# A change to a kernel

A Trainium2 kernel in Tile. Each change is traced through the code before it is run; then its result is given, and at the end why.

## The inputs

From the reference program:

~~~python
kernel_name = 'mk_xattn_ffn_d2_seqx_r8_b64c0d'
~~~

The reference program's inputs, by name, type and shape:

~~~text
x: float32 [16, 128, 256]
fside_S2_0: float32 [128]
ctx_2048: float32 [16, 128, 256]
L0_xattn_k: float32 [16, 256]
L0_ffn_W: float32 [256, 256]
L0_ffn_bias: float32 [256]
L0_ffn_rw1: float32 [64, 256]
L0_ffn_rb1: float32 [64]
L0_ffn_rw2: float32 [32, 64]
L0_ffn_rb2: float32 [32]
L0_ffn_A: float32 [16, 16, 256]
L0_ffn_B: float32 [16, 256, 16]
L0_ffn_gates: float32 [16]
L1_xattn_wq: float32 [256, 256]
L1_xattn_bq: float32 [256]
L1_xattn_wkv: float32 [512, 256]
L1_xattn_bkv: float32 [512]
L1_xattn_wp: float32 [256, 256]
L1_xattn_bp: float32 [256]
L1_ffn_router_w: float32 [32, 256]
L1_ffn_expert_bias: float32 [32]
L1_ffn_gate_w: float32 [32, 128, 256]
L1_ffn_up_w: float32 [32, 128, 256]
L1_ffn_down_w: float32 [32, 256, 128]
L1_ffn_shared_gate_w: float32 [128, 256]
L1_ffn_shared_up_w: float32 [128, 256]
L1_ffn_shared_down_w: float32 [256, 128]
~~~

## The kernel

This version passes the check below. Parts that the changes do not touch are left out, as marked.

~~~python
from contextlib import ExitStack
import concourse.bass as bass
import concourse.tile as tile
from concourse import mybir
from concourse.masks import make_identity
from concourse._compat import with_exitstack
F32 = mybir.dt.float32
U32 = mybir.dt.uint32
I32 = mybir.dt.int32
ET = mybir.EngineType
AF = mybir.ActivationFunctionType
ALU = mybir.AluOpType
AX = mybir.AxisListType
P = 128
B = 16
S = 128
# ... lines 17 to 19 left out
NF = S // NH
G = 4
NG = B // G
GT = G * S
# ... lines 24 to 26 left out
HW = 32
E1, TOPK, HID = 32, 4, 128
T = B * S
LATE = B - G
# ... lines 31 to 35 left out
ZB = 4
XW = D + 2
NO_ROW = 2 * T * TOPK
EPS = 1e-5
ROUND = 12582912.0
# ... lines 41 to 46 stand in the diff
        self.stages, self.engine, self.table = [], None, None
    def op(self, engine, ns):
        if self.t is None:
            return
        begin = self.t if engine == self.engine else self.t + self.HOP
        end = self.free_at[engine] = max(begin, self.free_at.get(engine, 0)) + ns
        if engine != "GP":
            self.t, self.engine = end, engine
# ... lines 55 to 59 left out
    def mark(self, *event, t=None):
        self.events[event] = self.t if t is None else t
    def take(self, tag, tile):
        if self.t is not None:
            done = self.banks[tag][1]
            self.open[id(tile)] = (done, len(done), tile)
            done.append(None)
    def done(self, tile):
        done, k, _ = self.open.pop(id(tile))
        done[k] = self.t
    def when(self, need):
        if isinstance(need, str):
            tag, _, n = need.partition("*")
            bufs, done = self.banks[tag]
            slots = [len(done) + i - bufs for i in range(int(n or 1))]
            times = [0 if k < 0 else done[k] if k < len(done) else None for k in slots]
            return None if None in times else max(times)
# ... lines 77 to 98 stand in the diff
            self.t = None
class Timed:
    def __init__(self, engine, key, order):
        self.engine, self.key, self.order = engine, key, order
    def __getattr__(self, name):
        call = getattr(self.engine, name)
        def told(*args, **kw):
            ins = call(*args, **kw)
            if self.order.t is not None:
                self.order.op(self.key, self.length(name, args, kw))
            return ins
        return told
    def length(self, name, args, kw):
# ... lines 112 to 121 left out
        if self.key == "PE":
# ... lines 123 to 127 left out
        if self.key == "A":
            scaled = any(not isinstance(kw.get(k, 0), (int, float)) for k in ("scale", "bias"))
            f = self.order.function(args[2].name) if name == "activation" else 0
            return f + 210 + 0.76 * n + (150 if scaled else 0)
        if self.key == "GP":
# ... lines 133 to 140 left out
def kernel_body(
# ... lines 142 to 156 left out
    wq,
# ... lines 158 to 161 left out
    wp,
# ... lines 163 to 167 left out
):
    nc = tc.nc
    order = Order()
    mark, done = order.mark, order.done
    V, A, PE, GP = [
        Timed(eng, key, order)
        for eng, key in ((nc.vector, "V"), (nc.scalar, "A"), (nc.tensor, "PE"), (nc.gpsimd, "GP"))
# ... lines 175 to 177 left out
    def open_psum(name, **banks):
# ... lines 179 to 182 left out
        order.banks = {tag: (bufs, []) for tag, bufs in banks.items()}
    def bank(tag, name):
        tile = psum["tiles"].tile([P, 512], F32, tag=tag, name=name, bufs=psum["banks"][tag])
        order.take(tag, tile)
# ... lines 187 to 190 left out
        return bank("b", name)
    def ps_c(name):
        return bank("c", name)
    open_psum("ps_conv", a=4, b=2, c=2)
# ... lines 195 to 201 stand in the diff
    ident = keep.tile([P, P], F32, name="ident")
    make_identity(nc, ident)
    flipped = keep.tile([P, P], F32, name="flipped")
    GP.memset(flipped, 0.0)
# ... lines 206 to 238 left out
    def layernorm_stats(src, n, pool, name, own=""):
        mv = pool.tile([P, n, 2], F32, tag=f"ln_mv{own}", bufs=1 if own != "" else 2, name=f"mv_{name}")
        for j in range(n):
            st = pool.tile([P, 6], F32, tag="ln_st", name=f"st_{name}_{j}", bufs=4)
            V.bn_stats(st, src[:, j, :])
            V.bn_aggr(mv[:, j, :], st)
# ... lines 245 to 250 left out
        for _ in range(3):
# ... lines 252 to 256 left out
    def normalize(dst, src, n, rs, nb):
        for j in range(n):
            A.activation(
                dst[:, j, :], src[:, j, :], AF.Identity, bias=nb[:, j : j + 1], scale=rs[:, j : j + 1]
            )
    def layernorm(dst, src, n, pool, name):
        rs, nb = layernorm_stats(src, n, pool, name)
        normalize(dst, src, n, rs, nb)
    def transpose_two(dst, src, j0, name, copy=None, bank=ps_b):
        pt = bank(f"pt_{name}_{j0}")
        ptv = pt.rearrange("p (j c s) -> p j c s", j=2, c=NC2)
        for j in range(2):
            for c in range(NC2):
                PE.transpose(ptv[:, j, c, :], src[:, j0 + j, c * P : (c + 1) * P], ident)
        (copy or evacuate)(dst[:, :, j0 : j0 + 2, :].rearrange("p c j s -> p j c s"), ptv)
    def transpose_pair(dst, src, name):
        for j0 in range(0, src.shape[1], 2):
            transpose_two(dst, src, j0, name)
    def quantize(dst, src, n, pool, name, own=""):
        am = pool.tile([P, n], F32, tag=f"q_am{own}", bufs=1 if own != "" else 2, name=f"am_{name}")
        V.tensor_reduce(am, src, AX.X, ALU.max, apply_absolute_value=True)
# ... lines 278 to 281 left out
        for j in range(n):
            V.tensor_scalar(dst[:, j, :], src[:, j, :], rs[:, j : j + 1], ROUND, ALU.mult, ALU.add)
        return sc
    def unquantize(dst, n, sc):
        for j in range(n):
            V.tensor_scalar(
                dst[:, j, :], dst[:, j, :], ROUND, sc[:, j : j + 1], ALU.subtract, ALU.mult
# ... lines 289 to 291 left out
    x1 = [keep.tile([P, G, D], F32, name=f"x1_{g}") for g in range(NG)]
    rows_i = keep.tile([P, B, TOPK], I32, name="rows_i")
    hit = keep.tile([P, B, E1], F32, name="hit")
    before = keep.tile([P, LATE + 1, E1], F32, name="before")
    V.memset(before[:, 0, :], 0.0)
    before_late = keep.tile([P, B - LATE + 1, E1], F32, name="before_late")
# ... lines 298 to 302 left out
    result_u = keep.tile([P, B, TOPK], U32, name="result_u")
    GP.iota(result_u, pattern=[[P * TOPK, B], [1, TOPK]], base=0, channel_multiplier=TOPK)
    mid_pool = tc.tile_pool(name="mid", bufs=1)
    mid = mid_pool.__enter__()
    kTs = [mid.tile([P, NC2, 2, GT], F32, name=f"kT_{i}") for i in range(2)]
    vas = [mid.tile([P, G, HEADS, HW], F32, name=f"va_{i}") for i in range(2)]
    cT = mid.tile([P, NC2, B, S], F32, name="cT")
# ... lines 310 to 312 left out
    with tc.tile_pool(name="conv", bufs=1) as cp:
        xs = []
        for g in range(NG):
            t = cp.tile([P, G, D], F32, name=f"xs_{g}")
            nc.sync.dma_start(t, x[g * G : (g + 1) * G].rearrange("b s d -> s b d"))
            xs.append(t)
        HB = B // 2
        for hf in range(2):
            cols = slice(hf * HB * S, (hf + 1) * HB * S)
            A.dma_start(cTf[:, :, cols], ctxT[:, cols].rearrange("(c p) t -> p c t", p=P))
        tt = cp.tile([P, NF, D], F32, name="tt")
        row = kpad.shape[1]
        for f in range(0, NF, 2):
            tr = cp.tile([P, 2, D], F32, tag="tr", name=f"tr_{f}", bufs=3)
            nc.sync.dma_start(tr, bass.AP(kpad.tensor, f * row, [[1, P], [row, 2], [1, D]]))
            pt = ps_c(f"ptt_{f}")
            PE.matmul(pt, flipped, tr.rearrange("p f l -> p (f l)"), start=True, stop=True)
            evacuate(tt[:, f : f + 2, :].rearrange("p f l -> p (f l)"), pt)
        skip_bc = cp.tile([P, S], F32, name="skip_bc")
        A.dma_start(skip_bc, skip.partition_broadcast(P))
        def load(src, shape, name, pool=mid, eng=None):
            t = pool.tile(shape, F32, name=name)
            (eng or nc.sync).dma_start(t, src)
# ... lines 336 to 349 left out
        bq_sb = load(bq, [P, NC2], "bq_sb")
# ... lines 351 to 357 left out
        kq = mid.tile([P, 2], F32, name="kq")
        V.tensor_scalar(kq[:, 1:2], odd, 0.25 / DH, None, ALU.mult)
        V.tensor_scalar(kq[:, 0:1], kq[:, 1:2], -1.0, 0.25, ALU.mult, ALU.add)
        bkq = mid.tile([P, NC2, 2], F32, name="bkq")
        for i in range(2):
            V.tensor_scalar(bkq[:, :, i], bk_sb, kq[:, i : i + 1], None, ALU.mult)
        zero = cp.tile([P, 2 * XW], F32, name="zero")
        GP.memset(zero, 0.0)
        for e in range(E1):
            rows = xs_dram[e * T : e * T + ZB * P]
            nc.sync.dma_start(
                rows.rearrange("(m p n) d -> p m (n d)", p=P, n=2),
# ... lines 370 to 372 left out
        vT = cp.tile([P, NC2, B, S], F32, name="vT")
        for g in range(NG):
# ... lines 375 to 377 left out
        oT = cp.tile([P, NC2, B, S], F32, name="oT")
        cube = [P, HB, NH, NH]
        for hf in range(2):
            bs = slice(hf * HB, (hf + 1) * HB)
            for f in range(NF):
                ch = slice(f * NH, (f + 1) * NH)
                kv = []
                for c in range(NC2):
                    t = cp.tile([P, 512], F32, tag=f"kv{c}", name=f"kv{c}_{hf}_{f}", bufs=3)
# ... lines 387 to 392 left out
                    kv.append(t)
                y = [ps_a(f"y{c}_{hf}_{f}") for c in range(NC2)]
# ... lines 395 to 397 left out
                for c in range(NC2):
                    pr = cp.tile([P, 512], F32, tag="pr", name=f"pr{c}_{hf}_{f}", bufs=3)
# ... lines 400 to 407 left out
            for c in range(NC2):
                flat = [P, HB, S]
                t1 = cp.tile(flat, F32, tag="sk1", name=f"sk1_{hf}_{c}", bufs=1)
                GP.tensor_tensor(t1, vT[:, c, bs, :], cT[:, c, bs, :], ALU.mult)
                GP.tensor_tensor(t1, t1, skip_bc.unsqueeze(1).to_broadcast(flat), ALU.mult)
                sk = cp.tile([P, HB * NF], F32, tag="sk", name=f"sk_{hf}_{c}", bufs=2)
# ... lines 414 to 416 left out
                t2 = cp.tile([P, HB * NF, NH], F32, tag="sk2", name=f"sk2_{hf}_{c}", bufs=1)
# ... lines 418 to 425 left out
            for b0 in range(hf * HB, (hf + 1) * HB, 2):
                po = ps_b(f"po_{b0}")
                pov = po.rearrange("p (j c l) -> p j c l", j=2, c=NC2)
                for j in range(2):
                    for c in range(NC2):
                        PE.transpose(pov[:, j, c, :], oT[:, c, b0 + j, :], ident)
                g, j0 = divmod(b0, G)
                V.tensor_tensor(
                    x1[g][:, j0 : j0 + 2, :],
                    xs[g][:, j0 : j0 + 2, :],
                    po.rearrange("p (j d) -> p j d", j=2),
# ... lines 437 to 440 left out
    def apart(ins, group, done):
        tc.declare_no_dep(ins, group=group, reason="disjoint rows")
        tc.add_to_no_dep_group(group, ins)
        done.append(ins)
    def after(ins, done):
        for d in done:
            tc.add_manual_dep(ins, d.name, sync_dep, reason="rows of all")
    at_pool = tc.tile_pool(name="at", bufs=2, reuse_waits="tile")
    gw = at_pool.__enter__()
    rt_pool = tc.tile_pool(name="rt", bufs=2, side="right", reuse_waits="tile")
    rt = rt_pool.__enter__()
# ... lines 452 to 458 left out
    acc = x1
    open_psum("ps_groups", s=3, b=2, v=1, c=2)
    def onehot(dst, idx, n, name):
        V.tensor_tensor(
            dst,
# ... lines 464 to 467 left out
    def top8(src, name, pool, own=""):
        n = src.shape[1]
        mx = pool.tile([P, n, 8], F32, tag=f"mx{own}", bufs=1 if own != "" else 2, name=f"mx_{name}")
        ix = pool.tile([P, n, 8], U32, tag=f"ix{own}", bufs=1 if own != "" else 2, name=f"ix_{name}")
        for j in range(n):
            V.max(mx[:, j, :], src[:, j, :])
            V.max_index(ix[:, j, :], mx[:, j, :], src[:, j, :])
        ixf = pool.tile([P, n, 8], F32, tag=f"ixf{own}", bufs=1 if own != "" else 2, name=f"ixf_{name}")
# ... lines 476 to 495 stand in the diff
            sc = quantize(wd, w, NC2, gw, nm, "w")
            unquantize(wd, NC2, sc)
            yield from turned(wdT[nm], wd, 0, nm)
            mark(nm)
# ... lines 500 to 529 stand in the diff
                bv_bc.rearrange("p (h d) -> p h d", d=DH),
                ALU.add,
            )
            done(pv)
        mark("k", t4)
    def prepare(g):
# ... lines 536 to 565 stand in the diff
        done(pl)
# ... lines 567 to 576 stand in the diff
        c2 = tile([P, G], "c2")
        V.tensor_tensor(c2, e2, c1, ALU.mult)
        co = tile(small, "co")
        oh = tile(small, "oh0")
        onehot(co, ixf[:, :, 0], E0, "co")
        V.tensor_tensor(co, co, c1.unsqueeze(2).to_broadcast(small), ALU.mult)
        onehot(oh, ixf[:, :, 1], E0, "oh")
        V.tensor_tensor(oh, oh, c2.unsqueeze(2).to_broadcast(small), ALU.mult)
# ... lines 585 to 591 stand in the diff
                    PE.matmul(
                        pas[j0][:, j * D : (j + 1) * D], xT[:, c, j0 + j, :], at_sb[:, c, :],
# ... lines 594 to 600 stand in the diff
                co[:, j0 : j0 + 2, :].unsqueeze(3).to_broadcast([P, 2, E0, R0]), ALU.mult,
# ... lines 602 to 608 stand in the diff
                for c in range(NC2):
# ... lines 610 to 616 stand in the diff
            )
            done(pf)
        def flat(j0):
            return wxs[j0].rearrange("p j e r -> p j (e r)")
# ... lines 621 to 623 left out
        wxTs[0] = tile([P, NC2, 2, S], "wxT")
        yield from turned(wxTs[0], flat(0), 0, f"w{g}_0")
        yield from weighted(2)
        yield from wide(0)
        wxTs[2] = tile([P, NC2, 2, S], "wxT")
        yield from turned(wxTs[2], flat(2), 0, f"w{g}_2")
# ... lines 630 to 647 stand in the diff
            for c in range(NC2):
                PE.matmul(
# ... lines 650 to 657 stand in the diff
        mark("prep", g)
    ready = {}
    QUARTERS = 4 * B
    ss, exs, pavs, ohs = {}, {}, {}, {}
    def scores():
# ... lines 663 to 669 stand in the diff
            for c in range(NC2):
                for i in range(2):
                    rows = slice((r + i) * HW, (r + i + 1) * HW)
                    PE.matmul(
                        ss[n + i][:, c * 2 * S : (c + 1) * 2 * S].rearrange("p (h m) -> p h m", h=2),
                        ready[g][rows, c, seq], kTs[g % 2][rows, c, :, seq],
                        start=True, stop=True, tile_position=((r + i) * HW, 0),
                    )
# ... lines 678 to 684 stand in the diff
            V.tensor_reduce(nm, scv, AX.X, ALU.max)
            exs[n] = gw.tile([P, 4, S], F32, tag="ex", name=f"ex_{n}", bufs=4)
            V.tensor_tensor(exs[n], scv, nm.unsqueeze(2).to_broadcast([P, 4, S]), ALU.subtract)
            done(sc)
            mark("shifted", n)
# ... lines 690 to 709 stand in the diff
            PE.matmul(
                pavs[b][a * HW : (a + 1) * HW, r * S : (r + 1) * S],
                vas[g % 2][:, j, a // 2 * NH + r * 2 + a % 2, :], eT[:, a, :], start=True, stop=True,
                tile_position=(0, a * HW),
# ... lines 714 to 734 stand in the diff
        ob = gw.tile([P, 1, D], F32, tag="ob", name=f"ob_{b}")
        V.tensor_tensor(
            ob.rearrange("p one (h d) -> p (one h) d", d=DH), pov[:, :, 0:DH],
            rd.unsqueeze(2).to_broadcast([P, HEADS, DH]), ALU.mult,
        )
# ... lines 740 to 758 stand in the diff
    xT4s = {}
    def scatter(row, b, k):
        d = GP.indirect_dma_start(
            out=xs_dram, in_=row, in_offset=None,
# ... lines 763 to 765 left out
        if b < LATE:
            early_scatters.append(d.ins)
        else:
            tc.add_to_no_dep_group("late", d.ins)
    def route(b0, n):
        g, j0 = divmod(b0, G)
# ... lines 772 to 780 stand in the diff
        else:
            xn = ra.tile([P, n, D], F32, tag="xnr", name=f"xnr_{b0}")
# ... lines 783 to 789 stand in the diff
        for j in range(0, n, 2):
# ... lines 791 to 797 stand in the diff
            for c in range(NC2):
                PE.matmul(
                    plv[:, j, :], xT4[:, c, j, :], rw_sb[:, c, :],
                    start=(c == 0), stop=(c == NC2 - 1),
                )
        shape = [P, n, E1]
# ... lines 804 to 820 stand in the diff
        V.tensor_scalar(um, u, 1.0, None, ALU.subtract)
        one = tmp("one")
        V.tensor_scalar(one, um, 0.0, None, ALU.is_equal)
# ... lines 824 to 841 stand in the diff
        four = [P, n, TOPK, E1]
        oh = rt.tile(four, F32, tag="oh4", name=f"oh4_{b0}", bufs=1)
        V.tensor_tensor(
            oh, iota_f.unsqueeze(1).unsqueeze(1).to_broadcast(four),
            ixf[:, :, :TOPK].unsqueeze(3).to_broadcast(four), ALU.is_equal,
        )
        tiles = slice(b0, b0 + n)
# ... lines 849 to 855 stand in the diff
        PE.matmul(prv, ones, sums[:, i0 : i0 + n, :].rearrange("p j e -> p (j e)"), start=False, stop=True)
        pick = rt.tile(four, F32, tag="pick", name=f"pick_{b0}", bufs=1)
        V.tensor_tensor(pick, oh, sco.unsqueeze(2).to_broadcast(four), ALU.mult)
        share = rt.tile([P, n, TOPK], F32, tag="share", name=f"share_{b0}")
        V.tensor_reduce(share, pick, AX.X, ALU.add)
        sm = rt.tile([P, n], F32, tag="sm", name=f"sm_{b0}")
# ... lines 862 to 868 left out
        V.tensor_tensor(
            row, prv.rearrange("p (j e) -> p j e", j=n),
            first.unsqueeze(1).to_broadcast(shape), ALU.add,
        )
        done(pr)
        V.tensor_tensor(pick, oh, row.unsqueeze(2).to_broadcast(four), ALU.mult)
        rows_f = rt.tile([P, n, TOPK], F32, tag="rows_f", name=f"rows_f_{b0}")
        V.tensor_reduce(rows_f, pick, AX.X, ALU.add)
        V.tensor_copy(rows_i[:, tiles, :], rows_f)
        for j in range(n):
            for k in range(TOPK):
                if last:
                    row = xe[:, j, k, :]
                else:
                    row = ra.tile([P, XW], F32, tag="xrow", name=f"xrow_{b0}_{j}_{k}", bufs=6)
                    GP.tensor_copy(row[:, :D], xn[:, j, :])
# ... lines 885 to 900 stand in the diff
        blocks_left(slice(0, E1))
# ... lines 902 to 930 stand in the diff
                    pd[:, j * D : (j + 1) * D],
# ... lines 932 to 962 stand in the diff
        over = rt.tile([E1, RB - 1], F32, name="over", bufs=1)
        V.tensor_scalar(over, full[:E1, :], n, None, ALU.is_lt)
        more = rt.tile([E1, 1], F32, name="more", bufs=1)
# ... lines 966 to 975 stand in the diff
        past = rt.tile([P, E1], F32, name="past", bufs=1)
        V.tensor_scalar(past, cm[:, 0, :], part_f, None, ALU.is_le)
        er = rt.tile([P, 2], F32, name="er", bufs=1)
        V.tensor_reduce(er[:, 0:1], past, AX.X, ALU.add)
# ... lines 980 to 986 left out
        of = rt.tile([P, E1], F32, name="of", bufs=1)
        V.tensor_scalar(of, iota_f, er[:, 0:1], None, ALU.is_equal)
        V.tensor_tensor(of, of, rows_e, ALU.mult)
        rest = rt.tile([P, 1], F32, name="rest", bufs=1)
        V.tensor_reduce(rest, of, AX.X, ALU.add)
# ... lines 992 to 1009 stand in the diff
        blocks_left(slice(E1, NBLK))
    xs_blocks = xs_dram.rearrange("(n p) d -> n p d", p=P)
    def load_rows(b, rb):
        xb = yp.tile([P, XW], F32, tag="xb", name=f"xb_{b}", bufs=14)
        ld = nc.sync.dma_start(xb, xs_blocks[rb].rearrange("n p d -> (n p) d"))
        if b < E1:
            tc.declare_no_dep(ld.ins, group="late", reason="disjoint rows")
# ... lines 1017 to 1020 left out
    def turn(b, xb):
        pt = ps_b(f"xbt_{b}")
        for c in range(NC2):
            PE.transpose(pt[:, c * P : (c + 1) * P], xb[:, c * P : (c + 1) * P], ident)
        xbT = yp.tile([P, NC2, P], F32, tag="xbT", name=f"xbT_{b}", bufs=4)
        evacuate(xbT.rearrange("p c n -> p (c n)"), pt[:, :D])
        return xbT
    def hidden(b, xbT, w):
        pgu = ps_a(f"pgu_{b}")
        for c in range(NC2):
            PE.matmul(
                pgu[:, : 2 * P], xbT[:, c, :], w(c * 2 * HID, 2 * HID),
# ... lines 1033 to 1035 left out
        V.tensor_scalar(
            gu.rearrange("p w n -> p (w n)"), pgu[:, : 2 * P], 7.0, -7.0, ALU.min, ALU.max
        )
        A.activation(gu[:, 0, :], gu[:, 0, :], AF.Silu)
        hb = yp.tile([P, P], F32, tag="hb", name=f"hb_{b}", bufs=5)
        V.tensor_tensor(hb, gu[:, 0, :], gu[:, 1, :], ALU.mult)
        return hb
    def turn_hidden(b, hr):
        pt = ps_b(f"hbt_{b}")
        PE.transpose(pt[:, :P], hr, ident)
        hb = yp.tile([P, P], F32, tag="hbT", name=f"hbT_{b}", bufs=3)
        evacuate(hb, pt[:, :P])
        return hb
    def down(b, xb, hb, w):
        pd = ps_c(f"pdb_{b}")
        PE.matmul(pd[:, :D], hb, w(up0, D), start=True, stop=True)
        result(b, xb, pd)
    def result(b, xb, pd):
        yb = yp.tile([P, D], F32, tag="yb", name=f"yb_{b}", bufs=16)
        A.activation(yb, pd[:, :D], AF.Copy, scale=xb[:, D + 1 : D + 2])
# ... lines 1056 to 1066 left out
    def combine(pool):
        ygs = []
        for j in range(B):
# ... lines 1070 to 1074 left out
            ygs.append(yg)
        for j, yg in enumerate(ygs):
            dst = acc[j // G][:, j % G, :]
            E = {1: GP, 2: PE, 5: GP, 7: PE, 9: GP, 11: PE, 13: GP}.get(j, V)
            if E is PE:
                pt = ps_a(f"sum_{j}")
                for k in range(TOPK):
                    PE.matmul(pt[:, :D], ident, yg[:, k * D : (k + 1) * D], start=(k == 0), stop=False)
                PE.matmul(pt[:, :D], ident, dst, start=False, stop=True)
                A.copy(dst, pt[:, :D])
            else:
                E.tensor_tensor(yg[:, : 2 * D], yg[:, : 2 * D], yg[:, 2 * D :], ALU.add)
                E.tensor_tensor(yg[:, :D], yg[:, :D], yg[:, D : 2 * D], ALU.add)
                E.tensor_tensor(dst, dst, yg[:, :D], ALU.add)
            if j % 2:
                (nc.scalar if j % 4 == 1 else nc.sync).dma_start(
                    out[j - 1 : j + 1].rearrange("b s d -> s b d"),
                    acc[j // G][:, j % G - 1 : j % G + 1, :],
                )
    def chain(*stages):
# ... lines 1095 to 1116 stand in the diff
                PE.matmul(
                    pgu[:, i * P : (i + 1) * P], w((c * 2 + i) * HID, HID), xbT[:, c, :],
# ... lines 1119 to 1162 stand in the diff
    mid_pool.__exit__(None, None, None)
    wt_pool = tc.tile_pool(name="wt", bufs=1, reuse_waits="tile")
    wts = wt_pool.__enter__().tile([P, E1, moe_w.shape[2]], F32, name="wts")
    yp_pool = tc.tile_pool(name="yp", bufs=1, reuse_waits="tile")
# ... lines 1167 to 1175 left out
    def row_block(q):
        rb = nc.values_load(
            table[0:1, 1, q : q + 1], engines=[ET.SP], min_val=0, max_val=NRB - 1,
            skip_runtime_bounds_check_because="a block of the table",
# ... lines 1180 to 1186 stand in the diff
    open_psum("ps_blocks", a=4, b=2, c=2)
    LEAD, TURN, LAG = 8, 2, 3
    xbs, xbTs, hbs, ws = {}, {}, {}, {}
    def work_off(lo, hi):
        for i in range(lo - LEAD, hi + LAG):
# ... lines 1192 to 1195 left out
            if lo <= b < hi:
                xbTs[b] = turn(b, xbs[b])
# ... lines 1198 to 1204 left out
            if lo <= b < hi:
                down(b, xbs.pop(b), hbs.pop(b), ws.pop(b))
# ... lines 1207 to 1216 left out
def _inputs(i):
# ... lines 1218 to 1232 left out
    return {
        "x": a("x"),
        "ctxT": a("ctx_2048").transpose(2, 0, 1).reshape(D, B * S),
        "kpad": kpad,
        "skip": a("fside_S2_0").reshape(1, S),
# ... lines 1238 to 1246 left out
        "wq": a("L1_xattn_wq"),
# ... lines 1248 to 1251 left out
        "wp": a("L1_xattn_wp").reshape(D, NC2, 4, 2, DH).transpose(0, 2, 1, 3, 4).reshape(D, D),
# ... lines 1253 to 1257 left out
def kernel(**inputs):
# ... lines 1259 to 1265 left out
    for name, v in _inputs(inputs).items():
        v = _np.ascontiguousarray(v)
        arrays[f"in_{name}_dram"] = v
        args.append(
            nc.dram_tensor(f"in_{name}_dram", v.shape, _mybir.dt.from_np(v.dtype), kind="ExternalInput").ap()
        )
    args.append(nc.dram_tensor("out_0_dram", (B, S, D), F32, kind="ExternalOutput").ap())
# ... lines 1273 to 1276 left out
~~~

## The check

Each version is built for the chip and then run in the instruction-level simulator with its race detector on. The run must end, and the outputs must be finite and agree with the reference within bounds. A version can fail by a data race, a semaphore race, a deadlock, NaN or inf, wrong values, a read of memory that it has not written, or a refusal by the build. The simulator fills memory that was never written with NaN and refuses most reads of bytes that still belong to an earlier tile. Tile gives a tile its slot at its first write; tiles of one tag take their slots in the order in which the code first writes them, while other ready work may be reordered; a deadlock over slots is found when the kernel is built.

## Change 1, to the kernel above

~~~diff
--- before.py
+++ after.py
@@ -41,6 +41,7 @@
 RSQRT_BITS = float(0x5F3759DF)
 class Order:
     HOP = 150
+    NEAR = 143
     def __init__(self):
         self.t = None
         self.free_at, self.events, self.banks, self.open = {}, {}, {}, {}
@@ -77,22 +78,27 @@
         if isinstance(need[-1], int) and need[-1] < 0:
             return 0
         return self.events.get(need)
-    def add(self, stage, late=0):
-        self.stages.append([stage, 0, next(stage) or [], late])
+    def add(self, stage, due=0):
+        self.stages.append([stage, 0, next(stage), due])
     def run(self, *until):
         while self.stages and not (until and all(e in self.events for e in until)):
-            best = None
+            can = []
             for st in self.stages:
-                times = [self.when(n) for n in st[2]]
+                times = [self.when(n) for n in st[2][1:]]
                 if None not in times:
                     t = max([st[1], *times])
-                    if best is None or t + st[3] < best[0]:
-                        best = (t + st[3], t, st)
-            assert best, [st[2] for st in self.stages]
-            _, self.t, st = best
-            self.engine = None
+                    begin, engine = min(
+                        (max(t, self.free_at.get(e, 0)), e) for e in st[2][0].split("|")
+                    )
+                    can.append((begin, engine, st[3](begin) if callable(st[3]) else st[3], t, st))
+            assert can, [st[2] for st in self.stages]
+            begin, engine, *_ = min(can, key=lambda c: c[:3])
+            _, self.engine, _, self.t, st = min(
+                (c for c in can if c[1] == engine and c[0] <= begin + self.NEAR),
+                key=lambda c: (c[2], c[0]),
+            )
             try:
-                st[2] = next(st[0]) or []
+                st[2] = next(st[0])
                 st[1] = self.t + self.HOP
             except StopIteration:
                 self.stages.remove(st)
@@ -195,7 +201,7 @@
     flip = [0]
     def evacuate(dst, src):
         flip[0] ^= 1
-        if flip[0]:
+        if flip[0] if order.t is None else order.engine == "V":
             V.tensor_copy(dst, src)
         else:
             A.copy(dst, src)
@@ -476,20 +482,25 @@
         V.tensor_copy(ixf, ix)
         return mx, ixf
     def turned(dst, src, j0, name):
-        yield ["b"]
+        yield ["PE", "b"]
         pt = ps_b(f"pt_{name}_{j0}")
         ptv = pt.rearrange("p (j c s) -> p j c s", j=2, c=NC2)
         for j in range(2):
             for c in range(NC2):
                 PE.transpose(ptv[:, j, c, :], src[:, j0 + j, c * P : (c + 1) * P], ident)
-        yield
-        A.copy(dst[:, :, j0 : j0 + 2, :].rearrange("p c j s -> p j c s"), ptv)
+        yield ["A|V"]
+        evacuate(dst[:, :, j0 : j0 + 2, :].rearrange("p c j s -> p j c s"), ptv)
         done(pt)
+    def scaled(dst, src, scale, add):
+        if order.engine == "V":
+            V.tensor_scalar(dst, src, scale, add, ALU.mult, ALU.add)
+        else:
+            A.activation(dst, src, AF.Identity, bias=add, scale=scale)
     wdT = {nm: gw.tile([P, NC2, NC2, P], F32, name=f"{nm}_dT", bufs=1) for nm in ("wq", "wp")}
     wqdT, wpdT = [wdT[nm].rearrange("p c o s -> p c (o s)") for nm in ("wq", "wp")]
     def quantized_weights():
         for i, (nm, src) in enumerate((("wq", wq), ("wp", wp))):
-            yield
+            yield ["DMA"]
             w = rt.tile([P, NC2, D], F32, tag=f"gu{i}", name=f"{nm}_sb", bufs=1)
             nc.sync.dma_start(w, src.rearrange("(c p) o -> p c o", p=P))
             wd = rt.tile([P, NC2, D], F32, tag="pick", name=f"{nm}_d", bufs=1)
@@ -500,30 +511,26 @@
     def keys_values(t4):
         cols = slice(t4 * GT, (t4 + 1) * GT)
         for o in range(NC2):
-            yield ["c", ("pav", 16 * (t4 - 1) - 1)]
+            yield ["PE", "c", ("pav", 16 * (t4 - 1) - 1)]
             pk = ps_c(f"pk_{t4}_{o}")
             for c in range(NC2):
                 PE.matmul(
                     pk, wkv_sb[:, c, o * P : (o + 1) * P], cTf[:, c, cols],
                     start=(c == 0), stop=(c == NC2 - 1),
                 )
-            yield
-            V.tensor_scalar(
-                kTs[t4 % 2][:, o, 0, :], pk, kq[:, 0:1], bkq[:, o, 0:1], ALU.mult, ALU.add
-            )
-            A.activation(
-                kTs[t4 % 2][:, o, 1, :], pk, AF.Identity, bias=bkq[:, o, 1:2], scale=kq[:, 1:2]
-            )
+            for i in range(2):
+                yield ["A|V"]
+                scaled(kTs[t4 % 2][:, o, i, :], pk, kq[:, i : i + 1], bkq[:, o, i : i + 1])
             done(pk)
         for b in range(t4 * G, (t4 + 1) * G):
-            yield ["c"]
+            yield ["PE", "c"]
             pv = ps_c(f"pv_{b}")
             for c in range(NC2):
                 PE.matmul(
                     pv[:, :D], cT[:, c, b, :], wkv_sb[:, c, D : 2 * D],
                     start=(c == 0), stop=(c == NC2 - 1),
                 )
-            yield
+            yield ["V"]
             V.tensor_tensor(
                 vas[t4 % 2][:, b % G, :, 0:DH],
                 pv[:, :D].rearrange("p (h d) -> p h d", d=DH),
@@ -536,30 +543,30 @@
         own = g % 2
         def tile(shape, tag):
             return gw.tile(shape, F32, tag=f"{tag}{own}", name=f"{tag}_{g}", bufs=1)
-        yield [("prep", g - 2)]
+        yield ["V", ("prep", g - 2)]
         xn = tile([P, G, D], "xn")
         rs, nb = layernorm_stats(x1[g], G, gw, f"b{g}", own)
-        yield
+        yield ["A"]
         normalize(xn, x1[g], G, rs, nb)
         GP.tensor_tensor(x1[g], x1[g], bias0_bc.unsqueeze(1).to_broadcast([P, G, D]), ALU.add)
         xT = tile([P, NC2, G, S], "xT")
         for j0 in range(0, G, 2):
             yield from turned(xT, xn, j0, f"f{g}")
         xTf = xT.rearrange("p c j s -> p c (j s)")
-        yield ["c"]
+        yield ["PE", "c"]
         ph = ps_c(f"ph_{g}")
         for c in range(NC2):
             PE.matmul(ph[:RH, :], rw1_sb[:, c, :], xTf[:, c, :], start=(c == 0), stop=(c == NC2 - 1))
-        yield
+        yield ["A"]
         hT = tile([RH, GT], "hT")
         A.activation(hT, ph[:RH, :], AF.Silu, bias=rb1_sb)
         done(ph)
-        yield ["c"]
+        yield ["PE", "c"]
         pl = ps_c(f"pl_{g}")
         plv = pl[:, : G * E0].rearrange("p (j e) -> p j e", j=G)
         for j in range(G):
             PE.matmul(plv[:, j, :], hT[:, j * S : (j + 1) * S], rw2_sb, start=True, stop=True)
-        yield
+        yield ["V"]
         small = [P, G, E0]
         lg = tile(small, "lg0")
         V.tensor_tensor(lg, plv, rbg.unsqueeze(1).to_broadcast(small), ALU.add)
@@ -567,10 +574,10 @@
         mx, ixf = top8(lg, f"r{g}", gw, own)
         df = tile([P, G], "df")
         V.tensor_tensor(df, mx[:, :, 1], mx[:, :, 0], ALU.subtract)
-        yield
+        yield ["A"]
         e2 = tile([P, G], "e2")
         A.activation(e2, df, AF.Exp)
-        yield
+        yield ["V"]
         c1 = tile([P, G], "c1")
         V.tensor_scalar(c1, e2, 1.0, None, ALU.add)
         V.reciprocal(c1, c1)
@@ -585,7 +592,7 @@
         V.tensor_tensor(co, co, oh, ALU.add)
         pas, wxs, wxTs = {}, {}, {}
         def low(j0):
-            yield ["c"]
+            yield ["PE", "c"]
             pas[j0] = ps_c(f"pa_{g}_{j0}")
             for j in range(2):
                 for c in range(NC2):
@@ -594,7 +601,7 @@
                         start=(c == 0), stop=(c == NC2 - 1),
                     )
         def weighted(j0):
-            yield
+            yield ["V"]
             wxs[j0] = tile([P, 2, E0, R0], "wx")
             V.tensor_tensor(
                 wxs[j0], pas[j0].rearrange("p (j e r) -> p j e r", j=2, e=E0),
@@ -602,7 +609,7 @@
             )
             done(pas[j0])
         def wide(j0):
-            yield ["c"]
+            yield ["PE", "c"]
             pf = ps_c(f"pf_{g}_{j0}")
             for j in range(2):
                 o = pf[:, j * D : (j + 1) * D]
@@ -610,7 +617,7 @@
                     PE.matmul(o, xT[:, c, j0 + j, :], wt_sb[:, c, :], start=(c == 0), stop=False)
                 for c in range(NC2):
                     PE.matmul(o, wxTs[j0][:, c, j, :], bt_sb[:, c, :], start=False, stop=(c == NC2 - 1))
-            yield
+            yield ["V"]
             V.tensor_tensor(
                 x1[g][:, j0 : j0 + 2, :], x1[g][:, j0 : j0 + 2, :],
                 pf.rearrange("p (j d) -> p j d", j=2), ALU.add,
@@ -630,18 +637,18 @@
         yield from wide(2)
         xn = tile([P, G, D], "xn")
         rs, nb = layernorm_stats(x1[g], G, gw, f"c{g}", own)
-        yield
+        yield ["A"]
         normalize(xn, x1[g], G, rs, nb)
         GP.tensor_tensor(x1[g], x1[g], bp_bc.unsqueeze(1).to_broadcast([P, G, D]), ALU.add)
-        yield
+        yield ["V"]
         sc = quantize(xn, xn, G, gw, f"x{g}", own)
-        yield
+        yield ["V"]
         unquantize(xn, G, sc)
         xT = tile([P, NC2, G, S], "xT")
         for j0 in range(0, G, 2):
             yield from turned(xT, xn, j0, f"q{g}")
         for o in range(NC2):
-            yield ["c", ("wq",), ("S", 8 * (g - 2) - 1)]
+            yield ["PE", "c", ("wq",), ("S", 8 * (g - 2) - 1)]
             if o == 0:
                 qT = gw.tile([P, NC2, GT], F32, tag="qT", name=f"qT_{g}", bufs=3)
             pq = ps_c(f"pq_{g}_{o}")
@@ -650,8 +657,11 @@
                     pq, wqdT[:, c, o * P : (o + 1) * P], xT[:, c].rearrange("p j s -> p (j s)"),
                     start=(c == 0), stop=(c == NC2 - 1),
                 )
-            yield
-            A.activation(qT[:, o, :], pq, AF.Identity, bias=bq_sb[:, o : o + 1])
+            yield ["A|V"]
+            if order.engine == "V":
+                V.tensor_scalar(qT[:, o, :], pq, bq_sb[:, o : o + 1], None, ALU.add)
+            else:
+                A.activation(qT[:, o, :], pq, AF.Identity, bias=bq_sb[:, o : o + 1])
             done(pq)
         ready[g] = qT
         mark("q", g)
@@ -663,7 +673,7 @@
         for n in range(0, QUARTERS, 2):
             b, r = divmod(n, 4)
             g, j = divmod(b, G)
-            yield [("q", g), ("k", g), "s*2"]
+            yield ["PE", ("q", g), ("k", g), "s*2"]
             seq = slice(j * S, (j + 1) * S)
             for i in range(2):
                 ss[n + i] = bank("s", f"s_{n + i}")
@@ -678,7 +688,7 @@
             mark("S", n // 2)
     def shifted():
         for n in range(QUARTERS):
-            yield [("S", n // 2), ("turn", n - 4)]
+            yield ["V", ("S", n // 2), ("turn", n - 4)]
             sc = ss.pop(n)
             scv = sc.rearrange("p (a m) -> p a m", a=4)
             nm = gw.tile([P, 4], F32, tag="nm", name=f"nm_{n}", bufs=4)
@@ -690,20 +700,20 @@
     def quarter(n):
         b, r = divmod(n, 4)
         g, j = divmod(b, G)
-        yield [("shifted", n), ("exp", n - 1)]
+        yield ["A", ("shifted", n), ("exp", n - 1)]
         ex = exs.pop(n)
         A.activation(ex, ex, AF.Exp)
         mark("exp", n)
-        yield ["b", ("turn", n - 1)]
+        yield ["PE", "b", ("turn", n - 1)]
         pt = ps_b(f"pe_{n}")
         for a in range(4):
             PE.transpose(pt[:, a * S : (a + 1) * S], ex[:, a, :], ident)
         mark("turn", n)
-        yield [("pav", n - 3)]
+        yield ["A|V", ("pav", n - 3)]
         eT = gw.tile([P, 4, S], F32, tag="eT", name=f"eT_{n}", bufs=3)
-        A.copy(eT.rearrange("p a n -> p (a n)"), pt)
+        evacuate(eT.rearrange("p a n -> p (a n)"), pt)
         done(pt)
-        yield [("pav", n - 1), *(["v"] if r == 0 else [])]
+        yield ["PE", ("pav", n - 1), *(["v"] if r == 0 else [])]
         if r == 0:
             pavs[b] = bank("v", f"pav_{b}")
         for a in range(4):
@@ -714,21 +724,21 @@
             )
         mark("pav", n)
         if r == 3:
-            yield [("po", b - 1)]
+            yield ["A|V", ("po", b - 1)]
             ohs[b] = gw.tile([P, 4, S], F32, tag="oh", name=f"oh_{b}", bufs=1)
             pav = pavs.pop(b)
-            A.copy(ohs[b].rearrange("p r n -> p (r n)"), pav)
+            evacuate(ohs[b].rearrange("p r n -> p (r n)"), pav)
             done(pav)
             mark("oh", b)
     def projected(b):
         g, j = divmod(b, G)
-        yield ["c", ("oh", b), ("po", b - 1), ("acc", b - 2)]
+        yield ["PE", "c", ("oh", b), ("po", b - 1), ("acc", b - 2)]
         oh = ohs.pop(b)
         po = ps_c(f"po_{b}")
         for r in range(4):
             PE.transpose(po[:, r * S : (r + 1) * S], oh[:, r, :], ident)
         mark("po", b)
-        yield
+        yield ["V"]
         pov = po.rearrange("p (h d) -> p h d", d=HW)
         rd = gw.tile([P, HEADS], F32, tag="rd", name=f"rd_{b}")
         V.reciprocal(rd, pov[:, :, DH])
@@ -740,19 +750,19 @@
         done(po)
         od = gw.tile([P, 1, D], F32, tag="od", name=f"od_{b}")
         sc = quantize(od, ob, 1, gw, f"o{b}")
-        yield ["b"]
+        yield ["PE", "b"]
         pt = ps_b(f"pot_{b}")
         for c in range(NC2):
             PE.transpose(pt[:, c * P : (c + 1) * P], od[:, 0, c * P : (c + 1) * P], ident)
-        yield
+        yield ["A"]
         oTb = gw.tile([P, NC2, S], F32, tag="oTb", name=f"oTb_{b}")
         A.activation(oTb.rearrange("p c n -> p (c n)"), pt[:, :D], AF.Identity, bias=minus_round)
         done(pt)
-        yield ["c", ("wp",)]
+        yield ["PE", "c", ("wp",)]
         pp = ps_c(f"pp_{b}")
         for c in range(NC2):
             PE.matmul(pp[:, :D], oTb[:, c, :], wpdT[:, c, :], start=(c == 0), stop=(c == NC2 - 1))
-        yield
+        yield ["V"]
         V.scalar_tensor_tensor(acc[g][:, j, :], pp[:, :D], sc, acc[g][:, j, :], ALU.mult, ALU.add)
         done(pp)
         mark("acc", b)
@@ -772,9 +782,9 @@
         src = acc[g][:, j0 : j0 + n, :]
         last = b0 >= LATE
         sums, i0, first = (before_late, b0 - LATE, row_late) if last else (before, b0, row0)
-        yield [("acc", b) for b in range(b0, b0 + n)]
+        yield ["V", ("routed", b0), *[("acc", b) for b in range(b0, b0 + n)]]
         rs, nb = layernorm_stats(src, n, rt, f"d{b0}")
-        yield
+        yield ["A"]
         if last:
             xe = rt.tile([P, n, TOPK, XW], F32, tag="xe", name=f"xe_{b0}", bufs=1)
             xn, ends = xe[:, :, 0, :D], xe[:, :, :, D:]
@@ -783,7 +793,7 @@
             ends = ra.tile([P, n, TOPK, 2], F32, tag="ends", name=f"ends_{b0}")
         normalize(xn, src, n, rs, nb)
         GP.tensor_copy(ends[:, :, :, 0].bitcast(U32), result_u[:, b0 : b0 + n, :])
-        yield [("shared", g - 2)]
+        yield ["DMA", ("shared", g - 2)]
         if j0 == 0:
             xT4s[g] = rt.tile([P, NC2, G, S], F32, tag="xT4", name=f"xT4_{g}")
         xT4 = xT4s[g][:, :, j0 : j0 + n, :]
@@ -791,7 +801,7 @@
             yield from turned(xT4, xn, j, f"m{b0}")
         if j0 + n == G:
             mark("xT4", g)
-        yield ["c"]
+        yield ["PE", "c"]
         pl = ps_c(f"pr_{b0}")
         plv = pl[:, : n * E1].rearrange("p (j e) -> p j e", j=n)
         for j in range(n):
@@ -804,17 +814,17 @@
         def tmp(name):
             return rt.tile(shape, F32, tag=name, name=f"{name}_{b0}", bufs=1)
         z = tmp("z")
-        yield
+        yield ["V"]
         V.tensor_copy(z, plv)
         done(pl)
-        yield
+        yield ["A"]
         e = tmp("e")
         A.activation(e, z, AF.Abs)
         A.activation(e, e, AF.Exp, scale=-1.0)
         if last:
             for j in range(n):
                 A.copy(xe[:, j, 1:, :D], xe[:, j, 0:1, :D].to_broadcast([P, TOPK - 1, D]))
-        yield
+        yield ["V"]
         u = tmp("u")
         V.tensor_scalar(u, e, 1.0, None, ALU.add)
         um = rt.tile(shape, F32, tag="row", name=f"um_{b0}", bufs=1)
@@ -824,18 +834,18 @@
         V.tensor_tensor(um, um, one, ALU.add)
         V.reciprocal(um, um)
         V.tensor_tensor(um, um, e, ALU.mult)
-        yield
+        yield ["A"]
         ln = tmp("ln")
         A.activation(ln, u, AF.Ln)
-        yield
+        yield ["V"]
         V.tensor_tensor(ln, ln, um, ALU.mult)
         V.tensor_tensor(one, one, e, ALU.mult)
         V.tensor_tensor(ln, ln, one, ALU.add)
         V.scalar_tensor_tensor(z, z, 0.0, ln, ALU.max, ALU.add)
         sco = tmp("sco")
-        yield
+        yield ["A"]
         A.activation(sco, z, AF.Sqrt)
-        yield
+        yield ["V"]
         bsc = tmp("bsc")
         V.tensor_tensor(bsc, sco, eb_bc.unsqueeze(1).to_broadcast(shape), ALU.add)
         _, ixf = top8(bsc, f"m{b0}", rt)
@@ -849,7 +859,7 @@
         V.tensor_reduce(hit[:, tiles, :], oh.rearrange("p j k e -> p j e k"), AX.X, ALU.add)
         for j in range(n):
             V.tensor_tensor(sums[:, i0 + j + 1, :], sums[:, i0 + j, :], hit[:, b0 + j, :], ALU.add)
-        yield ["c"]
+        yield ["PE", "c"]
         pr = ps_c(f"prank_{b0}")
         prv = pr[:, : n * E1]
         PE.matmul(prv, tri, hit[:, tiles, :].rearrange("p j e -> p (j e)"), start=True, stop=False)
@@ -885,16 +895,17 @@
                     GP.tensor_copy(row[:, D:], ends[:, j, k, :])
                 scatter(row, b0 + j, k)
         mark("rows", b0, t=order.free_at["GP"] + 2500)
+        mark("routed", b0 + n)
     def blocks_left(cols):
         free = rt.tile([P, NBLK], F32, tag="free", name=f"free_{cols.start}", bufs=1)[:, cols]
         V.tensor_scalar(free, left[:, cols], part_f, None, ALU.is_le)
         V.tensor_scalar(none[:, cols], free, float(NO_ROW), None, ALU.mult)
         V.tensor_scalar(bits[:, cols], free, 1.0, None, ALU.subtract)
     def first_counts():
-        yield ["c"]
+        yield ["PE", "c", ("routed", LATE)]
         pn = ps_c("pn_early")
         PE.matmul(pn[:, :E1], ones, before[:, LATE, :], start=True, stop=True)
-        yield
+        yield ["V"]
         V.tensor_copy(left[:, :E1], pn[:, :E1])
         V.scalar_tensor_tensor(row_late, pn[:, :E1], float(P), row0, ALU.max, ALU.add)
         done(pn)
@@ -902,29 +913,29 @@
         mark("first")
     up0 = NC2 * 2 * HID
     def shared_expert(g):
-        yield [("xT4", g)]
+        yield ["DMA", ("xT4", g)]
         xT4 = xT4s.pop(g)
         wgu = wsh[:, :up0].rearrange("p (c w i) -> p c w i", c=NC2, w=2)
         xTf = xT4.rearrange("p c j s -> p c (j s)")
         gu = []
         for w in range(2):
-            yield ["c"]
+            yield ["PE", "c", ("added", g - 1)]
             pgu = ps_c(f"pg{w}_{g}")
             for c in range(NC2):
                 PE.matmul(pgu, wgu[:, c, w, :], xTf[:, c, :], start=(c == 0), stop=(c == NC2 - 1))
-            yield
+            yield ["V"]
             t = rt.tile([P, GT], F32, tag=f"gu{w}", name=f"gus{w}_{g}", bufs=1)
             V.tensor_scalar(t, pgu, 7.0, -7.0, ALU.min, ALU.max)
             done(pgu)
             gu.append(t)
         mark("shared", g)
         gc, uc = gu
-        yield
+        yield ["A"]
         A.activation(gc, gc, AF.Silu)
-        yield
+        yield ["V"]
         V.tensor_tensor(uc, gc, uc, ALU.mult)
         for j0 in range(0, G, 2):
-            yield ["c"]
+            yield ["PE", "c"]
             pd = ps_c(f"pd_{g}_{j0}")
             for j in range(2):
                 PE.matmul(
@@ -932,31 +943,32 @@
                     uc[:, (j0 + j) * S : (j0 + j + 1) * S], wsh[:, up0 : up0 + D],
                     start=True, stop=True,
                 )
-            yield
+            yield ["V"]
             V.tensor_tensor(
                 acc[g][:, j0 : j0 + 2, :], acc[g][:, j0 : j0 + 2, :],
                 pd.rearrange("p (j d) -> p j d", j=2), ALU.add,
             )
             done(pd)
+        mark("added", g)
     count = keep.tile([1, 1], I32, name="count")
     table = keep.tile([1, 2, P], I32, name="table")
     def block_table():
-        yield ["c"]
+        yield ["PE", "c", ("routed", B)]
         pn = ps_c("pn")
         PE.matmul(pn[:E1, 0:1], before[:, LATE, :], ones[:, 0:1], start=True, stop=True)
         PE.matmul(pn[:E1, 1:2], before_late[:, B - LATE, :], ones[:, 0:1], start=True, stop=True)
         n_two = rt.tile([E1, 2], F32, name="n_two", bufs=1)
         n = rt.tile([E1, 1], F32, name="n_e", bufs=1)
-        yield
+        yield ["V"]
         V.tensor_copy(n_two, pn[:E1, 0:2])
         done(pn)
         V.scalar_tensor_tensor(n, n_two[:, 0:1], float(P), n_two[:, 1:2], ALU.max, ALU.add)
         own = rt.tile([E1, E1], F32, name="own", bufs=1)
         V.tensor_scalar(own, ident[:E1, :E1], n, None, ALU.mult)
-        yield ["c"]
+        yield ["PE", "c"]
         pw = ps_c("pw")
         PE.matmul(pw[:, :E1], ones[:E1, :], own, start=True, stop=True)
-        yield
+        yield ["V"]
         rows_e = rt.tile([P, E1], F32, name="rows_e", bufs=1)
         V.tensor_copy(rows_e, pw[:, :E1])
         done(pw)
@@ -966,10 +978,10 @@
         V.tensor_reduce(more, over, AX.X, ALU.add)
         more_bc = rt.tile([E1, P], F32, name="more_bc", bufs=1)
         V.tensor_copy(more_bc, more.to_broadcast([E1, P]))
-        yield ["c"]
+        yield ["PE", "c"]
         pc = ps_c("pc")
         PE.matmul(pc[:, : 2 * E1], more_bc, upto.rearrange("p a e -> p (a e)"), start=True, stop=True)
-        yield
+        yield ["V"]
         cm = rt.tile([P, 2, E1], F32, name="cm", bufs=1)
         V.tensor_copy(cm.rearrange("p a e -> p (a e)"), pc[:, : 2 * E1])
         done(pc)
@@ -992,18 +1004,18 @@
         V.scalar_tensor_tensor(rest, off, -float(P), rest, ALU.mult, ALU.add)
         more_own = rt.tile([NDYN, NDYN], F32, name="more_own", bufs=1)
         V.tensor_scalar(more_own, ident[:NDYN, :NDYN], rest[:NDYN, :], None, ALU.mult)
-        yield ["c"]
+        yield ["PE", "c"]
         pw = ps_c("pleft")
         PE.matmul(pw[:, :NDYN], ones[:NDYN, :], more_own, start=True, stop=True)
-        yield
+        yield ["V"]
         V.tensor_copy(left[:, E1:NBLK], pw[:, :NDYN])
         done(pw)
         V.tensor_scalar(er[:, 0:1], er[:, 0:1], float(E1 - 1), None, ALU.min)
-        yield ["c"]
+        yield ["PE", "c"]
         pe = ps_c("per")
         for i in range(2):
             PE.matmul(pe[0:1, i * P : (i + 1) * P], er[:, i : i + 1], ident, start=True, stop=True)
-        yield
+        yield ["V"]
         V.tensor_copy(table.rearrange("p a q -> p (a q)"), pe[0:1, : 2 * P])
         V.tensor_copy(count, cm[0:1, 0, E1 - 1 : E1])
         done(pe)
@@ -1095,22 +1107,22 @@
         for stage in stages:
             yield from stage
     def expert(b):
-        yield [("rows", LATE - 2), ("first",), ("xbt", b - 10), ("down", b - 14)]
+        yield ["DMA", ("rows", LATE - 2), ("first",), ("xbt", b - 10), ("down", b - 14)]
         nc.sync.dma_start(wts[:, b, :], moe_w[b])
         xb = load_rows(b, slice(b * RB, b * RB + 1))
         order.op("DMA", 1300)
         mark("in", b, t=order.free_at["DMA"] + 2500)
         w = own_weights(b)
-        yield ["b", ("in", b), ("xbt", b - 1)]
+        yield ["PE", "b", ("in", b), ("xbt", b - 1)]
         pt = ps_b(f"xbt_{b}")
         for c in range(NC2):
             PE.transpose(pt[:, c * P : (c + 1) * P], xb[:, c * P : (c + 1) * P], ident)
         mark("xbt", b)
-        yield [("pgu", b - 4)]
+        yield ["A|V", ("pgu", b - 4)]
         xbT = yp.tile([P, NC2, P], F32, tag="xbT", name=f"xbT_{b}", bufs=4)
         evacuate(xbT.rearrange("p c n -> p (c n)"), pt[:, :D])
         done(pt)
-        yield ["s", ("pgu", b - 1)]
+        yield ["PE", "s", ("pgu", b - 1)]
         pgu = bank("s", f"pgu_{b}")
         for i in range(2):
             for c in range(NC2):
@@ -1119,44 +1131,44 @@
                     start=(c == 0), stop=(c == NC2 - 1),
                 )
         mark("pgu", b)
-        yield [("hb", b - 3)]
+        yield ["V", ("hb", b - 3)]
         gu = yp.tile([P, 2, P], F32, tag="gu", name=f"gu_{b}", bufs=3)
         V.tensor_scalar(
             gu.rearrange("p w n -> p (w n)"), pgu[:, : 2 * P], 7.0, -7.0, ALU.min, ALU.max
         )
         done(pgu)
-        yield
+        yield ["A"]
         A.activation(gu[:, 0, :], gu[:, 0, :], AF.Silu)
-        yield [("down", b - 5)]
+        yield ["V", ("down", b - 5)]
         hb = yp.tile([P, P], F32, tag="hb", name=f"hb_{b}", bufs=5)
         V.tensor_tensor(hb, gu[:, 0, :], gu[:, 1, :], ALU.mult)
         mark("hb", b)
-        yield ["v", ("down", b - 1)]
+        yield ["PE", "v", ("down", b - 1)]
         pd = bank("v", f"pdb_{b}")
         PE.matmul(pd[:, :D], hb, w(up0, D), start=True, stop=True)
-        yield
+        yield ["A"]
         result(b, xb, pd)
         done(pd)
         mark("down", b)
     in_order = tc.manual_schedule(engines={ET.PE, ET.DVE, ET.Activation})
     in_order.__enter__()
     for g in range(NG):
-        order.add(prepare(g))
-    order.add(chain(*[keys_values(g) for g in range(NG)]))
-    order.add(quantized_weights())
-    order.add(scores())
-    order.add(shifted())
+        order.add(prepare(g), 20 * g - 24+ (0.9 if g == 1 else 0))
+        order.add(keys_values(g), 20 * g - (-2))
+    order.add(quantized_weights(), (-17))
+    order.add(scores(), 1)
+    order.add(shifted(), 1)
     for n in range(QUARTERS):
-        order.add(quarter(n))
+        order.add(quarter(n), n)
     for b in range(B):
-        order.add(projected(b))
-    order.add(
-        chain(
-            *[route(g * G, G) for g in range(NG - 2)], route(LATE - G, 2), route(LATE - 2, 2),
-            first_counts(), route(LATE, 2), route(LATE + 2, 2), block_table(),
-        )
-    )
-    order.add(chain(*[shared_expert(g) for g in range(NG)]), 1000)
+        order.add(projected(b), 4 * b + 4.5)
+    mark("routed", 0, t=0)
+    for b, n in ((0, 4), (4, 4), (8, 2), (10, 2), (12, 2), (14, 2)):
+        order.add(route(b, n), 4 * (b + n) + ((-12) if b < 8 else (-2)))
+    order.add(first_counts(), 4 * LATE + (-2))
+    order.add(block_table(), 4 * B + 1.5)
+    for g in range(NG):
+        order.add(shared_expert(g), QUARTERS + 16+ (-1)*g)
     order.run(("acc", B - 1), ("first",))
     ra_pool.__exit__(None, None, None)
     at_pool.__exit__(None, None, None)
@@ -1180,7 +1192,7 @@
         )
         return bass.ds(rb, 1)
     for b in range(E1):
-        order.add(expert(b), 1000)
+        order.add(expert(b), QUARTERS + (-10) + 0.73*b)
     order.run()
     in_order.__exit__(None, None, None)
     rt_pool.__exit__(None, None, None)
~~~

### Trace

1. The diff, in order.
 - `Order`: adds `NEAR = 143`. `add` takes a `due`. `run` reads an engine name in `st[2][0]` and events in `st[2][1:]`.
 - `evacuate`: picks V or A by `order.engine` while the order runs.
 - `turned` (bank tag b) and the new `scaled`: A or V. The choice of A or V stands also in `keys_values` (c, `kTs`), `prepare` (`qT`), `quarter` (`eT`, `oh`) and `expert` (`xbT`).
 - `route`, `first_counts` and `block_table`: unchained, gated on `("routed", ...)`.
 - `shared_expert`: unchained, gated on `("added", g - 1)`.
 - `keys_values`: unchained.
 - Due values on every `order.add`. No shape or buffer count changes.

2. Does the driver still run? `can` holds `(begin, engine, due, t, st)`. The first `min` uses `c[:3]` and the second `(c[2], c[0])`, so generator lists are never compared. The first candidate found always meets `begin + NEAR`, so the second set is not empty. The unpack sets `self.engine` and `self.t`. Each printed yield begins with an engine string. A bare yield in a left-out line would break `st[2][1:]`, but no printed line has one.

3. Is `order.engine` still the chosen one when it is tested? `op` overwrites it after each op that is not GP. In `turned`, `evacuate` is the first op after `yield ["A|V"]`. In `keys_values` there is one yield per `scaled`. In `prepare` the test follows the yield directly. In `quarter` and `expert` only a tile() call, and for `oh` also `pavs.pop(b)`, stands between. Outside `run`, `order.t` is None and `flip` decides as before. Closed.

4. Operands of the new forms. `V.tensor_scalar(dst, src, kq[:, i:i+1], bkq[...], mult, add)` reads one PSUM tensor and two [P,1] fp32 scalars, and both scalars have one dtype as the Vector page of the Trainium skill asks. The A form computes func(scale*in+bias), the same value. `V.tensor_scalar(qT, pq, bq, None, ALU.add)` equals Identity with a bias. The V copy of `ptv` has free dims 2, 2, 128, all fp32, PSUM to SBUF. GpSimd gains no PSUM operand. Rounding differences are of fp32 size.

5. `keys_values` unchained: can a later group overwrite `kTs[g % 2]` before its readers are written? For t4=0 the event is `("pav", -17)` and for t4=1 `("pav", -1)`; both count as met, and they use different buffers. For t4=2 it is `("pav", 15)`. Quarter 15 is the last of batch 3, so scores S 0..7 and the `vas[0]` reads of group 0 have been traced. For t4=3 it is `("pav", 31)`, the end of group 1. The `vas` writes come later in the same generator. `scores` still needs `("k", g)`, marked after all four batches. Closed.

6. `route` unchained, with bufs=1 tags `z`, `row`, `pick`, `oh4` in `rt`. `mark("routed", 0, t=0)` opens route 0. Each route marks `b0 + n`: 4, 8, 10, 12, 14, 16, and each successor waits on exactly that number before its first op. So the routes remain serial, and `sums[:, i0]` is written before it is read. `pick` is shared with `quantized_weights`. A route needs `acc`, which needs `("wp",)`, marked after `wd` was transposed. Closed.

7. `first_counts` against `route(12, 2)`: both wait on `("routed", 12)`, and route 12 reads `row_late` through `first` near its end. Nothing printed gates that read on `("first",)`. Could the read be traced before the write? `first_counts` has two stages, PE then V, with due 46. Route 12 has due 54, also needs `acc` 12 and 13, and passes V, A, DMA, two transposes, a c bank, V, A, V, A, V, A, V and a second c bank before its read. Both start ready at the same mark at the earliest. Under the pick rule, earliest begin then lowest due within 143, `first_counts` would have to be starved through more than a dozen stages, two of them c stages that it beats on due. The order is fixed at trace time, so the write comes first although no event enforces it. Route 14 follows route 12.

8. `block_table` waits on `("routed", 16)`, so `before_late[:, 4]` is written. It writes `left[:, E1:NBLK]`, while `first_counts` writes `left[:, :E1]`; these are disjoint.

9. `shared_expert`: tags `gu0` and `gu1` have one buffer. Before its first c stage group g needs `("added", g - 1)`, marked after the last `uc` read; for g=0 the index -1 counts as met. `xT4` has two buffers: route needs `("shared", g - 2)`, marked after both matmul sets have read it. The add into `acc[g]` needs `("xT4", g)`, marked by the route that ends the group, after its layernorm read all its rows. No clobber.

10. Rotating tags across reordered stages.
 - `eT`, bufs=3: quarter n waits on `pav` n-3, so at most n-2, n-1 and n are live, even if n copies out before n-1.
 - `ex`, bufs=4: `turn` n-4. `oh`, bufs=1: `po` b-1.
 - `qT`, bufs=3: for g=3 the event is `("S", 7)`, the last reader of group 0.
 - `projected`: `acc` b-2 bounds `ob`, `od` and `sc` to two live.
 - `expert`: xbT `pgu` b-4 (4), gu `hb` b-3 (3), hb `down` b-5 (5), xb `down` b-14 (14).
 Each gate equals its depth, so no first write waits on a release later in an in-order queue.

11. PSUM tags: `when("c")` requires the tile two earlier to be done, and `"s*2"` checks two slots. Might the new picks leave no candidate? `pas[2]` may hold c while `turned` waits on b, which a quarter holds until `pav` n-3. A cycle through `pas[2]` needs c blocked this way while oh and v are also full. Due values favour the older quarters over the newer ones. A stuck state would trip `assert can` during the build; the printed times do not show one. Mixed A and V copies out of banks carry Tile's dependencies, so no bank collision follows.

12. The pool exits after `order.run(("acc", 15), ("first",))`. `first` implies `routed` 12, so every route using `ra` has been traced. Routes 12 and 14 use `xe` in `rt`. Acc 15 requires the prepares and quarters. `projected(14)` has due 60.5 against 64.5 and starts a batch earlier, so its `gw` reads come first. Expert loads retain `("rows", 10)` and `("first",)`.

13. Weighing: no printed line gives a certain fault. The riskiest new access is route 12's read of `row_late`, covered by due 46 and the two-stage length of `first_counts`. Next is a stuck pick over the c and b banks. The forecast is a pass.

Verdict before the run: it passes the check (chance of passing: 84 in 100).

### Result

The version passed the check.

## Why change 1 passed

A near version deadlocked:

~~~text
DeadlockException: Deadlock detected!
Tile gus0_1_3399 (needed by I-3400, InstTensorScalarPtr from kernel.py::112) is waiting for a slot of tag 'gu0' of pool 'rt' (bufs=1); all of that tag's slots are held by gus0_0_3290.
Tile pg1_1_3441 (needed by I-3442, InstMatmult from kernel.py::112) is waiting for a slot of tag 'c' of pool 'ps_groups' (bufs=2); all of that tag's slots are held by pg0_1_3376, po_8_3411.
If the tiles on a line above must be live at the same time, raise bufs= for their tag or give some of them another tag.
  line 1284, in kernel: with _tile.TileContext(nc) as tc:
~~~

From that version to this one:

~~~diff
--- before.py
+++ after.py
@@ -920,5 +920,5 @@
         gu = []
         for w in range(2):
-            yield ["PE", "c", ("shared", g - 1)]
+            yield ["PE", "c", ("added", g - 1)]
             pgu = ps_c(f"pg{w}_{g}")
             for c in range(NC2):
@@ -950,4 +950,5 @@
             )
             done(pd)
+        mark("added", g)
     count = keep.tile([1, 1], I32, name="count")
     table = keep.tile([1, 2, P], I32, name="table")
~~~

The easiest break is in `shared_expert`. The groups now stand as separate stages, and `t = rt.tile([P, GT], F32, tag=f"gu{w}", ..., bufs=1)` gives each tag one slot. PE, DVE and Activation are under `tc.manual_schedule`, so their traced order stays. Group 0 still reads `gus0_0` in `A.activation(gc, gc, AF.Silu)` and `V.tensor_tensor(uc, gc, uc, ALU.mult)` after `mark("shared", g)`, and `uc` in the `pd` matmuls.

The near version gated on `("shared", g - 1)`. Group 1's clamp into `gus0_1` could then be traced ahead of those reads. The message shows it: `gus0_1` waits for `gu0`, held by `gus0_0`. Likely the clamp stands on DVE ahead of group 0's multiply, which would free the slot. `pg1_1` waits for a `c` bank held by `pg0_1` and `po_8`. `pg0_1` is group 1's first product (w=0, g=1). The blocked clamp into `gus0_1` is its reader, so that bank stays held as well.

This version waits on `("added", g - 1)`, marked after the last `pd` add, so every reader of both slots is traced first. The deciding rule, that a slot's release must not stand behind its next first write in a kept order, comes from the code and the message.

On a chip. No chip run of this version is shown, and a pass in the simulator leaves that open.

The trace in hindsight. The forecast was right. Step 9 decided it: one buffer per tag, and `added` marked after the last `uc` read. It closed the place as "No clobber"; the near run shows a deadlock there instead. One false step: step 7 says route 12 passes "two transposes". With n=2, `range(0, n, 2)` gives one `turned` call, one PE stage of four `PE.transpose` calls. Its "more than a dozen" still holds: 13 stages precede the second c stage. Steps 7, 11 and 12 rest on due values and unprinted stage times. The result settles for this version that no `assert can` tripped and that no order fault showed around `row_late` or the pool exits. It proves no such order for other timings.

To carry over. When chained stages become independently ordered on engines with a manual schedule, check for each bufs=1 tag that the next user's gate is marked after the last reader of the old tile, not after its write.
